# A change to a kernel

A Trainium2 kernel in Tile for eight cores. Each change is traced through the code before it is run; then its result is given, and at the end why.

## The inputs

From the reference program:

~~~python
kernel_name = 'mk_metaformer_d2_conv_nhwc128_524ca1'
~~~

The reference program's inputs, by name, type and shape, before any split over the cores:

~~~text
x: bfloat16 [4, 64, 64, 128]
L0_conv_w_qkv: bfloat16 [128, 384]
L0_conv_w_out: bfloat16 [128, 128]
L0_conv_b_out: bfloat16 [128]
L0_ffn_W: bfloat16 [128, 128]
L0_ffn_V: bfloat16 [128, 128]
L0_ffn_gamma: bfloat16 [128]
L0_ffn_beta: bfloat16 [128]
L1_conv_in_proj_w: bfloat16 [512, 128]
L1_conv_conv_w: bfloat16 [256, 1, 3, 3]
L1_conv_conv_b: bfloat16 [256]
L1_conv_x_proj_w: bfloat16 [4, 40, 256]
L1_conv_dt_proj_w: bfloat16 [4, 256, 8]
L1_conv_dt_proj_b: bfloat16 [4, 256]
L1_conv_A_logs: bfloat16 [1024, 16]
L1_conv_Ds: bfloat16 [1024]
L1_conv_norm_g: bfloat16 [256]
L1_conv_norm_b: bfloat16 [256]
L1_conv_out_proj_w: bfloat16 [128, 256]
L1_ffn_gate_w: bfloat16 [64, 128]
L1_ffn_gate_b: bfloat16 [64]
L1_ffn_weight1: bfloat16 [64, 129, 512]
L1_ffn_weight2: bfloat16 [64, 513, 128]
~~~

## The kernel

This version passes the check below. Parts that the changes do not touch are left out, as marked.

~~~python
from concourse import mybir, bass
from concourse.libnrt import (
    TRN2_NUM_CORES_PER_NODE,
    PhysicalAddress,
    get_dma_mask_from_physical,
    logical_to_physical_core_id,
)
from concourse.masks import make_identity
DBG = False
F32 = mybir.dt.float32
BF = mybir.dt.bfloat16
ACT = mybir.ActivationFunctionType
ALU = mybir.AluOpType
AX = mybir.AxisListType
NODE = TRN2_NUM_CORES_PER_NODE
GROUPS = [list(range(8))]
L = 4096
H = 2048
NJ = 8
KROW = [0, 2, 1, 3]
SCORE_MAX = 60.0
GAIN_MAX = 1.1
def input_shard_spec():
    return {
        "x": (("core_a", "core_b"), None, None, None),
        "L1_ffn_weight1": (("core_a", "core_b", "hbm"), None, None),
        "L1_ffn_weight2": (("core_a", "core_b", "hbm"), None, None),
    }
def _phys(node_id_4):
    return [logical_to_physical_core_id(lg, node_id_4, trn_type="TRN2") for lg in range(NODE)]
def _engines(ps, pd, taken, count):
    free = get_dma_mask_from_physical(ps, pd) & ~taken
    mine = [e for e in range(16) if free >> e & 1][:count]
    assert len(mine) == count, (ps, pd, taken)
    return sum(1 << e for e in mine)
def exchange(tc, sends, outs, n_wait, stream=None):
    nc = tc.nc
    arms_alike = _phys(0) == _phys(1)
# ... lines 39 to 66 left out
def kernel(tc, ins, outs):
    nc = tc.nc
    V, S, G, T = nc.vector, nc.scalar, nc.gpsimd, nc.tensor
# ... lines 70 to 73 left out
    def dump(name, ap):
        if not DBG:
            return
        d = nc.dram_tensor("dbg_" + name, list(ap.shape), ap.dtype)
        nc.sync.dma_start(out=d[tuple(slice(None) for _ in ap.shape)], in_=ap)
    from contextlib import ExitStack
    es = ExitStack()
    with es:
# ... lines 82 to 84 left out
        def use_ln_exp(after):
            with tc.issue_after(after.ins):
                S.preload_act_table_set("natural_log_exp_and_others")
        identf = cst.tile([128, 128], F32, name="identf")
        make_identity(nc, identf[:])
        ident = cst.tile([128, 128], BF, name="ident")
        V.tensor_copy(ident[:], identf[:])
        jm = cst.tile([128, 128], BF, name="jm")
        V.memset(jm[:], 1.0 / 128)
        cen = cst.tile([128, 128], BF, name="cen")
        V.tensor_scalar(cen[:], identf[:], -1.0 / 128, None, ALU.add)
        jm2 = cst.tile([128, 128], BF, name="jm2")
        V.memset(jm2[:], 1.0 / 256)
        jn2 = cst.tile([128, 128], BF, name="jn2")
        V.memset(jn2[:], -1.0 / 256)
        cen2 = cst.tile([128, 128], BF, name="cen2")
        V.tensor_scalar(cen2[:], identf[:], -1.0 / 256, None, ALU.add)
        ones = cst.tile([128, 128], BF, name="ones")
        V.memset(ones[:], 1.0)
        onef = cst.tile([128, 1], F32, name="onef")
        V.memset(onef[:], 1.0)
        eps5 = cst.tile([128, 1], F32, name="eps5")
        V.memset(eps5[:], 1e-5)
        eps6 = cst.tile([128, 1], F32, name="eps6")
        V.memset(eps6[:], 1e-6)
        def load(name, shape, src, eng=None, dtype=BF):
            t = wts.tile(shape, dtype, name=name)
            (eng or nc.sync).dma_start(out=t[:], in_=src)
            return t
        big = es.enter_context(tc.sbuf_pool(name="big", bufs=1))
        yf2 = big.tile([128, 2, H], BF, name="yf2")
        yf = yf2[:]
        x2own = big.tile([128, H], BF, name="x2own")
        sz = [big.tile([128, H], BF, name=f"sz{b}") for b in range(2)]
        ysb = big.tile([128, 2, H], BF, name="ysb")
        es12 = es.enter_context(ExitStack())
        bx1 = es12.enter_context(tc.sbuf_pool(name="bx1", bufs=1))
        x1 = bx1.tile([128, 2, H], BF, name="x1")
        x1own = bx1.tile([128, H], BF, name="x1own")
        xT = bx1.tile([128, H], BF, name="xT")
        xtok = bx1.tile([128, 32, 128], BF, name="xtok")
# ... lines 126 to 130 left out
        hm2 = cst.tile([128, 2], F32, name="hm2")
        V.memset(hm2[:, 0:1], -30000.0)
        V.memset(hm2[:, 1:2], 0.0)
        hmask = cst.tile([128, 1], F32, name="hmask")
# ... lines 135 to 144 left out
        win_n = wts.tile([128, 4, 128], BF, name="win_n")
# ... lines 146 to 149 left out
        cw_b = wts.tile([128, 2, 9], BF, name="cw_b")
# ... lines 151 to 153 left out
        cb_b = wts.tile([128, 2], BF, name="cb_b")
# ... lines 155 to 157 left out
        wbc_n = wts.tile([128, 2, 128], BF, name="wbc_n")
        wr_n = wts.tile([32, 2, 128], BF, name="wr_n")
# ... lines 160 to 163 left out
        wdt_n = wts.tile([128, 4, 4, 8], BF, name="wdt_n")
        V.memset(wdt_n[:], 0.0)
        dtb_b = wts.tile([128, 4], BF, name="dtb_b")
        alog_b = wts.tile([128, 4, 16], BF, name="alog_b")
        ds_b = wts.tile([128, 4], BF, name="ds_b")
# ... lines 169 to 181 left out
        w1b_n = wts.tile([32, 128], BF, name="w1b_n")
        for e in range(8):
            nc.sync.dma_start(out=w1b_n[4 * e:4 * e + 4, :], in_=ins["L1_ffn_weight1"][e, 128, :].rearrange("(c p) -> c p", p=128))
        w1b = wts.tile([128, 32], F32, name="w1b")
        w2b_n = load("w2b_n", [8, 128], ins["L1_ffn_weight2"][:, 512, :])
        w2b = wts.tile([128, 8], F32, name="w2b")
        def tofp(name, src, shape):
            t = wts.tile(shape, F32, name=name)
            V.tensor_copy(t[:], src)
            return t
# ... lines 192 to 200 left out
        Am = wts.tile([128, 4, 16], F32, name="Am")
        dgc = wts.tile([128, 2, 9, 128], BF, name="dgc")
        for b in range(2):
            for t in range(9):
                G.tensor_scalar(dgc[:, b, t, :], ident[:], cwf[:, b, t:t + 1], None, ALU.mult)
        sel = wts.tile([64, 4, 128], BF, name="sel")
        G.memset(sel[:], 1.0)
# ... lines 208 to 210 left out
        WT = wts.tile([128, 128], BF, name="WT")
        VT = wts.tile([128, 128], BF, name="VT")
        winT = wts.tile([128, 4, 128], BF, name="winT")
        wbcT = wts.tile([128, 2, 128], BF, name="wbcT")
        wrT = wts.tile([128, 2, 32], BF, name="wrT")
        wdtT = wts.tile([32, 4, 128], BF, name="wdtT")
        woT = wts.tile([128, 2, 128], BF, name="woT")
        gwT = wts.tile([128, 64], BF, name="gwT")
        sD = wts.tile([128, 1], F32, name="sD")
        dgD = wts.tile([128, 128], BF, name="dgD")
        def ln_cm(pool, ps, src, dst, n, eps):
            for c0 in range(0, n, 512):
                w = min(512, n - c0)
                sl = slice(c0, c0 + w)
                pc = ps.tile([128, 512], F32, name="pc", tag="b")
                T.matmul(pc[:, :w], cen[:], src[:, sl], start=True, stop=True)
                sq = pool.tile([128, 512], BF, name="sq", bufs=2)
                S.activation(sq[:, :w], pc[:, :w], ACT.Square)
                pv = ps.tile([128, 512], F32, name="pv", tag="b")
                T.matmul(pv[:, :w], jm[:], sq[:, :w], start=True, stop=True)
                lnv = pool.tile([128, 512], F32, name="lnv", bufs=2)
# ... lines 232 to 234 left out
        with ExitStack() as st:
            p1 = st.enter_context(tc.sbuf_pool(name="p1", bufs=1))
            QT = p1.tile([128, H], BF, name="QT")
            KT = p1.tile([128, L], BF, name="KT")
            Vt = p1.tile([128, 32, 128], BF, name="Vt")
            xnt = p1.tile([128, 32, 128], BF, name="xnt")
            xn = p1.tile([128, L], BF, name="xn")
            ps = st.enter_context(tc.psum_pool(name="psA", bufs=1))
            pb = st.enter_context(tc.sbuf_pool(name="p1b", bufs=1))
            def slot():
                return ps.tile([128, 2, 512], F32, name="sp", bufs=3)
            mv = p1.tile([128, 32, 2], F32, name="mv")
            nr = p1.tile([128, 32, 2], F32, name="nr")
            gram = ps.tile([128, 512], F32, name="av")
            for g in range(4):
                gs = slice(8 * g, 8 * g + 8)
                for j in range(8 * g, 8 * g + 8):
                    bs6 = p1.tile([128, 6], F32, name="bs6", bufs=8)
# ... lines 253 to 268 left out
            gs_ = p1.tile([128, 128], BF, name="gs_")
            V.tensor_copy(gs_[:], gram[:, 0:128])
            gw = ps.tile([128, 512], F32, name="den")
            T.matmul(gw[:, 0:256], gs_[:], wqkv[:, 0:256], start=True, stop=True)
            gp = p1.tile([128, 256], BF, name="gp")
# ... lines 274 to 276 left out
            qn = p1.tile([128, 2], F32, name="qn")
            V.tensor_scalar(qn[:], gw[:, 256:258], 1e-24, None, ALU.max)
            S.activation(qn[:], qn[:], ACT.Ln)
            S.activation(qn[:], qn[:], ACT.Exp, scale=-0.5)
            ksc = p1.tile([128, 1], F32, name="ksc")
            V.tensor_scalar(ksc[:], qn[:, 0:1], qn[:, 1:2], 10.0, ALU.mult, ALU.mult)
            def make_q(c):
                sl = slice(512 * c, 512 * c + 512)
                pq = slot()
                T.matmul(pq[:, 0, :], wqkv[:, 0:128], xn[:, sl], start=True, stop=True)
                V.tensor_scalar(QT[:, sl], pq[:, 0, :], ksc[:], None, ALU.mult)
            def make_kv(c):
                sl = slice(512 * c, 512 * c + 512)
                pk = slot()
                T.matmul(pk[:, 0, :], wqkv[:, 128:256], xn[:, sl], start=True, stop=True)
                for j in range(4):
                    T.matmul(pk[:, 1, 128 * j:128 * j + 128], xn[:, 512 * c + 128 * j:512 * c + 128 * j + 128], wqkv[:, 256:384], start=True, stop=True)
                V.tensor_copy(KT[:, sl], pk[:, 0, :])
                V.tensor_copy(Vt[:, 4 * c:4 * c + 4, :], pk[:, 1, :].rearrange("p (a b) -> p a b", a=4))
# ... lines 296 to 298 left out
            def make_xT(i):
                pt = slot()
                for j in range(8):
                    T.matmul(pt[:, j // 4, 128 * (j % 4):128 * (j % 4) + 128], xtok[:, 8 * i + j, :], ident[:], start=True, stop=True)
                V.tensor_copy(xT[:, 1024 * i:1024 * i + 1024], pt[:].rearrange("p a b -> p (a b)"))
            def trs(lst):
                pt = slot()
                for i, (dst, src, np_, nf) in enumerate(lst):
                    T.matmul(pt[:nf, i // 4, 128 * (i % 4):128 * (i % 4) + np_], src, ident[:np_, :np_], start=True, stop=True)
                for i, (dst, src, np_, nf) in enumerate(lst):
                    V.tensor_copy(dst, pt[:nf, i // 4, 128 * (i % 4):128 * (i % 4) + np_])
# ... lines 310 to 319 left out
            def rest():
                S.activation(Am[:], alog_b[:], ACT.Exp)
                V.tensor_scalar(Am[:], Am[:], -1.0, None, ALU.mult)
                V.tensor_reduce(sD[:], ds_b[:], AX.X, ALU.add)
                V.tensor_scalar(dgD[:], ident[:], sD[:], None, ALU.mult)
            extra[(1, 20)] = rest
            flags = p1.tile([128, 2], F32, name="flags")
            flagi = wts.tile([1, 2], mybir.dt.int32, name="flagi")
            def guard():
                mx = p1.tile([128, 2], F32, name="mx")
                V.tensor_reduce(mx[:, 0:1], QT[:], AX.X, ALU.max, apply_absolute_value=True)
                V.tensor_reduce(mx[:, 1:2], KT[:], AX.X, ALU.max, apply_absolute_value=True)
                bd = p1.tile([128, 2], F32, name="bd")
# ... lines 333 to 336 left out
                bh = p1.tile([128, 2, 128], F32, name="bh")
                V.tensor_scalar(bh[:, 0, :], identf[:], bd[:, 0:1], None, ALU.mult)
                V.tensor_scalar(bh[:, 1, :], identf[:], bd[:, 1:2], None, ALU.mult)
                T.matmul(pt[0:1, 1, 0:256], onef[:, 0:1], bh[:].rearrange("p a b -> p (a b)"), start=True, stop=True)
                hsum = p1.tile([1, 8], F32, name="hsum")
                V.tensor_reduce(hsum[:, 0:4], pt[0:1, 1, 0:128].rearrange("p (h d) -> p h d", h=4), AX.X, ALU.add)
                V.tensor_reduce(hsum[:, 4:5], hsum[:, 0:4], AX.X, ALU.max)
                V.tensor_reduce(hsum[:, 5:6], pt[0:1, 1, 128:256], AX.X, ALU.max)
                V.tensor_scalar(hsum[:, 6:7], hsum[:, 4:5], SCORE_MAX, None, ALU.is_gt)
                V.tensor_scalar(hsum[:, 7:8], hsum[:, 5:6], GAIN_MAX, None, ALU.is_gt)
                V.tensor_copy(flagi[:], hsum[:, 6:8])
            extra[(2, 4)] = guard
            def attend(qsl, qt, score_bias, x):
                av = ps.tile([128, 512], F32, name="av")
                den = ps.tile([128, 512], F32, name="den")
                pend = []
                def flush(n_keep):
                    while len(pend) > n_keep:
                        kc, hp, pp, first, last = pend.pop(0)
                        for j in range(2):
                            h = 2 * hp + j
                            hs = slice(32 * h, 32 * h + 32)
                            h2 = (h + 2) % 4
                            T.matmul(av[hs, :], Vt[:, kc, hs], pp[:, j, :], start=first, stop=last, tile_position=(0, 32 * h))
                            T.matmul(den[32 * h2:32 * h2 + 32, :], ones[:, 0:32], pp[:, j, :], start=first, stop=last, tile_position=(0, 32 * h2))
                for kc in range(32):
                    ksl = slice(128 * kc, 128 * kc + 128)
                    x(kc)
                    sps = [slot(), slot()]
                    for h in range(4):
                        hs = slice(32 * h, 32 * h + 32)
                        T.matmul(sps[h // 2][:, h % 2, :], KT[hs, ksl], qt[hs, :], start=True, stop=score_bias is None)
                    if score_bias is not None:
                        for h in range(4):
                            hs = slice(32 * h, 32 * h + 32)
                            T.matmul(sps[h // 2][:, h % 2, :], ones[hs, :], score_bias[hs, :], start=False, stop=True)
                    flush(0)
                    for hp in range(2):
                        pp = pb.tile([128, 2, 512], BF, name="pp", bufs=5)
# ... lines 376 to 379 left out
                avs = pb.tile([128, 512], F32, name="avs", bufs=2)
                dns = pb.tile([128, 512], F32, name="dns", bufs=2)
# ... lines 382 to 385 left out
                o = pb.tile([128, 512], BF, name="o", bufs=2)
                V.tensor_tensor(o[:], avs[:], dns[:], ALU.mult)
                return o
            def project(qsl, o):
                sp = slot()
                T.matmul(sp[:, 0, :], wout[:], o[:], start=True, stop=True)
                V.scalar_tensor_tensor(x1own[:, qsl], sp[:, 0, :], bout[:], xT[:, qsl], ALU.add, ALU.add)
            with tc.manual_schedule(engines={mybir.EngineType.PE}):
                for qc in range(4):
                    qsl = slice(512 * qc, 512 * qc + 512)
                    o = attend(qsl, QT[:, qsl], None, lambda kc: extra.get((qc, kc), lambda: None)())
                    if qc < 3:
                        extra[(qc + 1, 3)] = lambda qsl=qsl, o=o: project(qsl, o)
# ... lines 399 to 401 left out
            with tc.If(bad_score == 1):
                Mneg = pb.tile([128, H], BF, name="Mneg")
                nmx = pb.tile([128, 128], BF, name="nmx")
                V.memset(nmx[:], 0.0)
                with tc.For_i(0, H, 128) as q0:
                    qb1 = pb.tile([128, 128], BF, name="qb1")
                    V.tensor_copy(qb1[:], QT[:, bass.ds(q0, 128)])
                    hm = pb.tile([128, 4, 8], F32, name="hm")
                    for h in range(4):
                        hs = slice(32 * h, 32 * h + 32)
                        for c in range(4):
                            sp = slot()
                            for j in range(2):
                                T.matmul(sp[:, j, :], qb1[hs, :], KT[hs, 1024 * c + 512 * j:1024 * c + 512 * j + 512], start=True, stop=True)
                            V.tensor_reduce(hm[:, h, 2 * c:2 * c + 2], sp[:], AX.X, ALU.max)
                    hx = pb.tile([128, 4], F32, name="hx")
                    V.tensor_reduce(hx[:], hm[:], AX.X, ALU.max)
                    V.tensor_scalar(nmx[:].rearrange("p (h d) -> p h d", d=32)[:, :, 0], hx[:], -1.0, None, ALU.mult)
                    sp = slot()
                    T.matmul(sp[:, 0, 0:128], nmx[:], ident[:], start=True, stop=True)
                    V.tensor_copy(Mneg[:, bass.ds(q0, 128)], sp[:, 0, 0:128])
                with tc.For_i(0, H, 512) as q0:
                    qb5 = pb.tile([128, 512], BF, name="qb5")
                    V.tensor_copy(qb5[:], QT[:, bass.ds(q0, 512)])
                    mb5 = pb.tile([128, 512], BF, name="mb5")
                    V.tensor_copy(mb5[:], Mneg[:, bass.ds(q0, 512)])
                    project(bass.ds(q0, 512), attend(bass.ds(q0, 512), qb5[:], mb5[:], lambda kc: None))
        def pair_ag(me):
            b, h = me - me % 2, me % 2
            return [(b + p, x1own[:], x1[:, h, :], 8) for p in range(2)]
# ... lines 432 to 434 left out
        NC = NJ + H
        with tc.sbuf_pool(name="p2", bufs=1) as p2:
            stat = p2.tile([128, 2], F32, name="stat")
            stats = p2.tile([128, 8, 2], F32, name="stats")
            wx = p2.tile([128, NC], BF, name="wx")
            wxn = p2.tile([128, NC], BF, name="wxn")
            hal = p2.tile([128, NJ], BF, name="hal")
            with tc.psum_pool(name="ps2", bufs=8) as ps, tc.sbuf_pool(name="p2a", bufs=1) as pa_:
                tn = pa_.tile([128, H], BF, name="tn")
                ln_cm(pa_, ps, x1own, tn, H, eps5)
                bst = pa_.tile([128, 4, 6], F32, name="bst")
                for c in range(4):
                    pw = ps.tile([128, 512], F32, name="pw", tag="b")
# ... lines 448 to 451 left out
                m2 = pa_.tile([128, 1], F32, name="m2")
                V.tensor_tensor(m2[:], stat[:, 0:1], stat[:, 0:1], ALU.mult)
                V.tensor_tensor(stat[:, 1:2], stat[:, 1:2], m2[:], ALU.add)
                th = pa_.tile([128, NJ], BF, name="th")
                ln_cm(pa_, ps, x1[:, 0, H - NJ:H], th, NJ, eps5)
                pw = ps.tile([128, 512], F32, name="pw", tag="b")
# ... lines 458 to 463 left out
            tot = p2.tile([128, 2], F32, name="tot")
            V.tensor_reduce(tot[:], stats[:].rearrange("p r f -> p f r"), AX.X, ALU.add)
            V.tensor_scalar(tot[:], tot[:], 0.125, None, ALU.mult)
            mm = p2.tile([128, 4], F32, name="mm")
            V.tensor_tensor(mm[:, 0:1], tot[:, 0:1], tot[:, 0:1], ALU.mult)
            V.tensor_tensor(mm[:, 1:2], tot[:, 1:2], mm[:, 0:1], ALU.subtract)
            V.tensor_scalar(mm[:, 1:2], mm[:, 1:2], 0.0, None, ALU.max)
            S.activation(mm[:, 1:2], mm[:, 1:2], ACT.Ln, bias=eps5[:])
            S.activation(mm[:, 1:2], mm[:, 1:2], ACT.Exp, scale=-0.5)
# ... lines 473 to 475 left out
            V.tensor_scalar(wxn[:], wx[:], mm[:, 2:3], mm[:, 3:4], ALU.mult, ALU.add)
            V.tensor_scalar(wxn[:, 0:NJ], wxn[:, 0:NJ], hmask[:], None, ALU.add)
            ya = p2.tile([128, NC + 2], BF, name="ya")
            yb = p2.tile([128, NC + 2], BF, name="yb")
# ... lines 480 to 482 left out
            with tc.psum_pool(name="psR", bufs=8) as ps:
                cuts = [(0, NJ + 512)] + [(NJ + 512 * c, NJ + 512 * c + 512) for c in range(1, 4)]
                for it in range(NJ):
                    src, dst = (ya, yb) if it % 2 == 0 else (yb, ya)
                    for lo, hi in [(0, NJ)] + [(NJ + 512 * c, NJ + 512 * c + 512) for c in range(4)]:
                        pr = ps.tile([128, 512], F32, name="pr")
# ... lines 489 to 493 left out
            with tc.If(bad_gain == 1):
                with tc.psum_pool(name="psF", bufs=4) as ps, tc.sbuf_pool(name="pF", bufs=1) as pf_:
                    tn = pf_.tile([128, L], BF, name="tn")
                    ln_cm(pf_, ps, x1f, tn, L, eps5)
                    wxf = pf_.tile([128, L], F32, name="wxf")
                    for c in range(8):
                        pw = ps.tile([128, 512], F32, name="pw", tag="b")
                        T.matmul(pw[:], WT[:], tn[:, 512 * c:512 * c + 512], start=True, stop=True)
                        V.tensor_scalar(wxf[:, 512 * c:512 * c + 512], pw[:], mm[:, 2:3], mm[:, 3:4], ALU.mult, ALU.add)
                    yfull = pf_.tile([128, L], BF, name="yfull")
                    ycol = pf_.tile([128, 1], BF, name="ycol")
                    V.memset(ycol[:], 0.0)
                    with tc.For_i(0, L, 32) as t0:
                        wc = pf_.tile([128, 32], F32, name="wc")
                        V.tensor_copy(wc[:], wxf[:, bass.ds(t0, 32)])
                        yc = pf_.tile([128, 32], BF, name="yc")
                        for j in range(32):
                            pr = ps.tile([128, 512], F32, name="pr", tag="b")
                            T.matmul(pr[:, 0:1], VT[:], ycol[:] if j == 0 else yc[:, j - 1:j], start=True, stop=True)
                            S.activation(yc[:, j:j + 1], pr[:, 0:1], ACT.Sigmoid, bias=wc[:, j:j + 1])
                        V.tensor_copy(ycol[:], yc[:, 31:32])
                        V.tensor_copy(yfull[:, bass.ds(t0, 32)], yc[:])
                    V.tensor_copy(yown[:, 1 + NJ:1 + NC], yfull[:, bass.ds(half * H, H)])
                    last = S.activation(ycol[:], ycol[:], ACT.Copy)
                    use_ln_exp(last)
            V.tensor_tensor(x2own[:], x1own[:], yown[:, 1 + NJ:1 + NC], ALU.add)
        es12.close()
        bcd = nc.dram_tensor("bcd", [128, 2, H], BF)
        HC = H // 2
        with ExitStack() as st:
            p3 = st.enter_context(tc.sbuf_pool(name="p3", bufs=1))
            dts = [p3.tile([128, 2, H], BF, name=f"dt{k}") for k in range(4)]
            xcd = [p3.tile([128, 2, H], BF, name=f"xcd{i}") for i in range(2)]
            cbp = p3.tile([64, H], BF, name="cbp")
            def seq(t, odd, c):
                if odd:
                    return t.rearrange("p a (w g) -> p g a w", g=32)[:, 4 * c:4 * c + 4, :, :]
                return t.rearrange("p a j -> p j a")[:, 256 * c:256 * c + 256, :]
            def tok(t, odd):
                if odd:
                    return t.rearrange("p (g a w) -> p g a w", g=4, a=2)
                return t.rearrange("p (j a) -> p j a", a=2)
            with tc.psum_pool(name="ps3", bufs=8) as ps, tc.sbuf_pool(name="p3a", bufs=1) as pa_:
                xn3own = pa_.tile([128, H], BF, name="xn3own")
                xn3t = pa_.tile([128, 2, H], BF, name="xn3t")
                ln_cm(pa_, ps, x2own, xn3own, H, eps6)
                def pair_xn(me):
                    b, h = me - me % 2, me % 2
                    return [(b + p, xn3own[:], xn3t[:, h, :], 8) for p in range(2)]
                exchange(tc, pair_xn, [xn3t[:]], 16)
                xn3 = xn3t[:].rearrange("p a b -> p (a b)")
                xc1 = pa_.tile([128, L], BF, name="xc1")
                pads = [pa_.tile([128, 66, 66], BF, name=f"pad{b}") for b in range(2)]
                for b in range(2):
                    for e in (0, 65):
                        G.memset(pads[b][:, e:e + 1, :], 0.0)
                        G.memset(pads[b][:, :, e:e + 1], 0.0)
                for b in (1, 0):
                    for c in range(8):
                        pi = ps.tile([128, 512], F32, name="pi", tag="b")
                        T.matmul(pi[:], winT[:, b, :], xn3[:, 512 * c:512 * c + 512], start=True, stop=True)
                        if c % 2:
                            V.tensor_copy(pads[b][:, 1 + 8 * c:9 + 8 * c, 1:65], pi[:].rearrange("p (a b) -> p a b", a=8))
                        else:
                            S.activation(pads[b][:, 1 + 8 * c:9 + 8 * c, 1:65], pi[:].rearrange("p (a b) -> p a b", a=8), ACT.Copy)
                for b in (1, 0):
                    for c in range(8):
                        pi = ps.tile([128, 512], F32, name="pcv", tag="b")
                        for t in range(9):
                            dy, dx = t // 3, t % 3
                            T.matmul(pi[:], dgc[:, b, t, :], pads[b][:, 8 * c + dy:8 * c + dy + 8, dx:dx + 64], start=t == 0, stop=t == 8)
                        if b:
                            S.activation(xc1[:, 512 * c:512 * c + 512], pi[:], ACT.Silu, bias=cbf[:, b:b + 1])
                        else:
                            for o in range(2):
                                S.activation(seq(xcd[o][:], o, c), tok(pi[:], o), ACT.Silu, bias=cbf[:, b:b + 1])
                BCs = pa_.tile([128, 2, H], BF, name="BCs")
                dr = pa_.tile([32, L], BF, name="dr")
                for c in range(8):
                    sl = slice(512 * c, 512 * c + 512)
                    xcv = seq(xcd[0][:], 0, c)
                    pi = ps.tile([128, 512], F32, name="pbc", tag="b")
                    T.matmul(pi[:], wbcT[:, 1, :], xc1[:, sl], start=True, stop=False)
                    T.matmul(pi[:], wbcT[:, 0, :], xcv, start=False, stop=True)
                    S.activation(seq(BCs[0:64], 0, c), tok(pi[0:64, :], 0), ACT.Copy)
                    V.tensor_copy(seq(BCs[64:128], 1, c), tok(pi[64:128, :], 1))
                    pd = ps.tile([128, 512], F32, name="pdr", tag="b")
                    T.matmul(pd[:32, :], wrT[:, 1, :], xc1[:, sl], start=True, stop=False)
                    T.matmul(pd[:32, :], wrT[:, 0, :], xcv, start=False, stop=True)
                    V.tensor_copy(dr[:, sl], pd[:32, :])
                nc.sync.dma_start(out=bcd[:, :, :], in_=BCs[:])
                csh = pa_.tile([64, 2, H], BF, name="csh")
                for k in range(4):
                    for i in range(2):
                        r0 = 32 * KROW[k] + 16 * i
                        nc.scalar.dma_start(out=csh[16 * k:16 * k + 16, i, :], in_=bcd[r0:r0 + 16, k // 2, :])
                V.tensor_tensor(cbp[:], csh[:, 0, :], csh[:, 1, :], ALU.mult)
                for b in range(2):
                    for c in range(4):
                        sl = slice(512 * c, 512 * c + 512)
                        pz = ps.tile([128, 512], F32, name="pz", tag="b")
                        T.matmul(pz[:], winT[:, 2 + b, :], xn3own[:, sl], start=True, stop=True)
                        S.activation(sz[b][:, sl], pz[:], ACT.Silu)
                for k in (0, 2, 1, 3):
                    for c in range(8):
                        sl = slice(512 * c, 512 * c + 512)
                        pd = ps.tile([128, 512], F32, name="pdt", tag="b")
                        T.matmul(pd[:], wdtT[:, k, :], dr[:, sl], start=True, stop=True)
                        last = S.activation(seq(dts[k][:], k % 2, c), tok(pd[:], k % 2), ACT.Softplus, bias=dtbf[:, k:k + 1])
                use_ln_exp(last)
            with tc.psum_pool(name="psY", bufs=1) as ps, tc.sbuf_pool(name="p3b", bufs=1) as pb:
                yflat = ysb[:].rearrange("p a b -> p (a b)")
                carr = pb.tile([128, 16], BF, name="carr")
                per_k, units = {}, []
                for k in (0, 2, 1, 3):
                    for i, hf in enumerate((0, 1) if k < 2 else (1, 0)):
                        for n in range(16):
                            units.append(dict(k=k, i=i, hf=hf, n=n, fwd=k < 2, fp=k // 2, sp=1 - k // 2, js=slice(HC * hf, HC * hf + HC)))
                def prepare(k):
                    dtu = pb.tile([128, 2, H], BF, name="dtu", bufs=2)
                    V.tensor_tensor(dtu[:], dts[k][:], xcd[k % 2][:], ALU.mult)
                    dS = pb.tile([128, H], BF, name="dS", bufs=1)
                    V.tensor_tensor(dS[:], dts[k][:, 0, :], dts[k][:, 1, :], ALU.add)
                    ek = pb.tile([128, H], BF, name="ek", bufs=1)
                    for c in range(2):
                        pe = ps.tile([128, HC], F32, name="pb", bufs=2)
                        for j in range(2):
                            cs = slice(HC * c + 512 * j, HC * c + 512 * j + 512)
                            T.matmul(pe[:, 512 * j:512 * j + 512], sel[:, k, :], cbp[:, cs], start=True, stop=True)
                        V.tensor_tensor(ek[:, HC * c:HC * c + HC], pe[:], dtu[:, k // 2, HC * c:HC * c + HC], ALU.mult)
                    per_k[k] = (dtu, dS, ek)
                def zero(u):
                    k, n, js, sp, fp = u["k"], u["n"], u["js"], u["sp"], u["fp"]
                    if k not in per_k:
                        prepare(k)
                    dtu, dS, ek = per_k[k]
                    r = 32 * KROW[k] + n
                    Bb = pb.tile([128, 2, HC], BF, name="Bb", bufs=3)
                    Cb = pb.tile([128, 2, HC], BF, name="Cb", bufs=4)
                    nc.sync.dma_start(out=Bb[:], in_=bcd[r:r + 1, :, js].to_broadcast([128, 2, HC]))
                    nc.sync.dma_start(out=Cb[:], in_=bcd[r + 16:r + 17, :, js].to_broadcast([128, 2, HC]))
                    ap = pb.tile([128, HC], F32, name="ap", bufs=3)
                    S.activation(ap[:], dS[:, js], ACT.Exp, scale=Am[:, k, n:n + 1])
                    a2 = pb.tile([128, 2, HC], BF, name="a2", bufs=4)
                    S.activation(a2[:], dts[k][:, :, js], ACT.Exp, scale=Am[:, k, n:n + 1])
                    u.update(Cb=Cb, Bb=Bb, ap=ap, a2=a2)
                def first(u, idx):
                    k, n, js, sp, fp = u["k"], u["n"], u["js"], u["sp"], u["fp"]
                    dtu, Bb, a2 = per_k[k][0], u["Bb"], u["a2"]
                    b2 = pb.tile([128, 2, HC], BF, name="b2", bufs=2)
                    V.tensor_tensor(b2[:], dtu[:, :, js], Bb[:], ALU.mult)
                    m1 = pb.tile([128, HC], BF, name="m1", bufs=2)
                    (G if idx % 5 == 2 else V).tensor_tensor(m1[:], a2[:, sp, :], b2[:, fp, :], ALU.mult)
                    pq = ps.tile([128, HC], F32, name="pb", bufs=2)
                    for src, st_, en in ((b2[:, sp, :], True, False), (m1[:], False, True)):
                        for j in range(2):
                            cs = slice(512 * j, 512 * j + 512)
                            T.matmul(pq[:, cs], ident[:], src[:, cs], start=st_, stop=en)
                    u["pq"] = pq
                def second(u):
                    n, sp, fp, fwd, i = u["n"], u["sp"], u["fp"], u["fwd"], u["i"]
                    gh = pb.tile([128, 2, HC + 4], BF, name="gh", bufs=2)
                    cc = 1 if fwd else HC + 2
                    if i == 0:
                        V.memset(gh[:, sp, cc:cc + 1], 0.0)
                    else:
                        V.tensor_copy(gh[:, sp, cc:cc + 1], carr[:, n:n + 1])
                    init = 0.0 if i == 0 else carr[:, n:n + 1]
                    hs = gh[:, sp, 2:HC + 2]
                    ap, pq = u["ap"], u["pq"]
                    if fwd:
                        V.tensor_tensor_scan(hs, ap[:], pq[:], init, ALU.mult, ALU.add)
                    else:
                        V.tensor_tensor_scan(hs[:, ::-1], ap[:, ::-1], pq[:, ::-1], init, ALU.mult, ALU.add)
                    if i == 0:
                        e = HC + 1 if fwd else 2
                        V.tensor_copy(carr[:, n:n + 1], gh[:, sp, e:e + 1])
                    p0 = 1 if fwd else 3
                    V.tensor_tensor(gh[:, fp, 2:HC + 2], u["a2"][:, fp, :], gh[:, sp, p0:p0 + HC], ALU.mult)
                    q2 = pb.tile([128, 2, HC], BF, name="q2", bufs=2)
                    G.tensor_tensor(q2[:], gh[:, :, 2:HC + 2], u["Cb"][:], ALU.mult)
                    u["q2"] = q2
                state = {}
                def third(u):
                    k, n, hf, js, fp, q2 = u["k"], u["n"], u["hf"], u["js"], u["fp"], u["q2"]
                    if k % 2:
                        yv = yflat.rearrange("p (g a w) -> p a w g", a=2, w=64)[:, :, 32 * hf:32 * hf + 32, :]
                    else:
                        yv = yflat.rearrange("p (j a) -> p a j", a=2)[:, :, js]
                    if n == 0:
                        yp = state["yp"] = ps.tile([128, 2, HC], F32, name="yp")
                        ek = per_k[k][2]
                        for a in range(2):
                            for j in range(2):
                                cs = slice(512 * j, 512 * j + 512)
                                lo = HC * hf + 512 * j
                                if k == 0:
                                    T.matmul(yp[:, a, cs], dgD[:], xcd[0][:, a, lo:lo + 512], start=True, stop=False)
                                elif k % 2:
                                    T.matmul(yp[:, a, cs], ident[:], yv[:, a, 16 * j:16 * j + 16, :], start=True, stop=False)
                                else:
                                    T.matmul(yp[:, a, cs], ident[:], yv[:, a, cs], start=True, stop=False)
                                if a == fp:
                                    T.matmul(yp[:, a, cs], ident[:], ek[:, lo:lo + 512], start=False, stop=False)
                    yp = state["yp"]
                    for a in range(2):
                        for j in range(2):
                            cs = slice(512 * j, 512 * j + 512)
                            T.matmul(yp[:, a, cs], ident[:], q2[:, a, cs], start=False, stop=n == 15)
                    if n == 15:
                        if k % 2:
                            S.activation(yv, yp[:].rearrange("p a (w g) -> p a w g", g=32), ACT.Copy)
                        else:
                            S.activation(yv, yp[:], ACT.Copy)
                E = mybir.EngineType
                with tc.manual_schedule(engines={E.PE, E.DVE, E.Pool, E.Activation}):
                    N = len(units)
                    for t in range(N + 3):
                        if t < N:
                            zero(units[t])
                        if 0 <= t - 1 < N:
                            first(units[t - 1], t - 1)
                        if 0 <= t - 2 < N:
                            second(units[t - 2])
                        if 0 <= t - 3 < N:
                            third(units[t - 3])
        dump("y", ysb[:])
        def pair_a2a(me):
            b, h = me - me % 2, me % 2
            return [(b + p, ysb[:, p, :], yf[:, h, :], 8) for p in range(2)]
        exchange(tc, pair_a2a, [yf], 16)
        with ExitStack() as st:
            p4 = st.enter_context(tc.sbuf_pool(name="p4", bufs=1))
            w1 = p4.tile([128, 8, 512], BF, name="w1")
            nc.sync.dma_start(out=w1[:], in_=ins["L1_ffn_weight1"][:, 0:128, :].rearrange("e d h -> d e h"))
            w2 = p4.tile([128, 8, 4, 128], BF, name="w2")
            for e in range(8):
                nc.sync.dma_start(out=w2[:, e], in_=ins["L1_ffn_weight2"][e, 0:512, :].rearrange("(c p) o -> p c o", p=128))
            x3 = p4.tile([128, H], BF, name="x3")
            tn4 = p4.tile([128, H], BF, name="tn4")
            lg = p4.tile([64, H], F32, name="lg")
            ostage = p4.tile([128, 16, 128], BF, name="ostage")
            with tc.psum_pool(name="ps4", bufs=8) as ps, tc.sbuf_pool(name="p4a", bufs=1) as pa_:
                for c in range(4):
                    sl = slice(512 * c, 512 * c + 512)
                    pcs, sqs = [], []
                    for b in range(2):
                        pc = ps.tile([128, 512], F32, name="pc", tag="b")
                        T.matmul(pc[:], cen2[:], yf[:, b, sl], start=True, stop=False)
                        T.matmul(pc[:], jn2[:], yf[:, 1 - b, sl], start=False, stop=True)
                        sq = pa_.tile([128, 512], BF, name="sq4", bufs=4)
                        S.activation(sq[:], pc[:], ACT.Square)
                        pcs.append(pc)
                        sqs.append(sq)
                    pv = ps.tile([128, 512], F32, name="pv", tag="b")
                    T.matmul(pv[:], jm2[:], sqs[0][:], start=True, stop=False)
                    T.matmul(pv[:], jm2[:], sqs[1][:], start=False, stop=True)
                    lnv = pa_.tile([128, 512], F32, name="lnv", bufs=2)
                    S.activation(lnv[:], pv[:], ACT.Ln, bias=eps5[:])
                    S.activation(lnv[:], lnv[:], ACT.Exp, scale=-0.5)
                    po = ps.tile([128, 512], F32, name="po", tag="b")
                    for b in range(2):
                        yn = pa_.tile([128, 512], BF, name="yn", bufs=2)
                        V.tensor_tensor(yn[:], pcs[b][:], lnv[:], ALU.mult)
                        V.tensor_scalar(yn[:], yn[:], ngf[:, b:b + 1], nbf[:, b:b + 1], ALU.mult, ALU.add)
                        V.tensor_tensor(yn[:], yn[:], sz[b][:, sl], ALU.mult)
                        T.matmul(po[:], woT[:, b, :], yn[:], start=b == 0, stop=b == 1)
                    V.tensor_tensor(x3[:, sl], po[:], x2own[:, sl], ALU.add)
                ln_cm(pa_, ps, x3, tn4, H, eps5)
                for c in range(4):
                    sl = slice(512 * c, 512 * c + 512)
                    pg = ps.tile([128, 512], F32, name="pg", tag="b")
                    T.matmul(pg[:64, :], gwT[:], tn4[:, sl], start=True, stop=True)
                    V.tensor_scalar(lg[:, sl], pg[:64, :], gbf[:], None, ALU.add)
            dump("x3", x3[:])
            st8 = p4.tile([64, 9], F32, name="st8")
            V.max(st8[:, 0:8], lg[:])
            nm = p4.tile([64, 1], F32, name="nm")
            V.tensor_scalar(nm[:], st8[:, 0:1], -1.0, None, ALU.mult)
            ex = p4.tile([64, H], F32, name="ex")
            S.activation(ex[:], lg[:], ACT.Exp, bias=nm[:], accum_out=st8[:, 8:9])
            sts = p4.tile([64, 2, 9], F32, name="sts")
            def pair_st(me):
                b, h = me - me % 2, me % 2
                return [(b + p, st8[:], sts[:, h, :], 4) for p in range(2)]
            exchange(tc, pair_st, [sts[:]], 8)
            gm = p4.tile([64, 16], F32, name="gm")
            V.tensor_copy(gm[:].rearrange("p (a b) -> p a b", a=2), sts[:, :, 0:8])
            g8 = p4.tile([64, 8], F32, name="g8")
            V.max(g8[:], gm[:])
            dm = p4.tile([64, 3], F32, name="dm")
            V.tensor_scalar(dm[:, 0:2], sts[:, :, 0], g8[:, 0:1], None, ALU.subtract)
            V.tensor_scalar(dm[:, 2:3], st8[:, 0:1], g8[:, 0:1], None, ALU.subtract)
            S.activation(dm[:], dm[:], ACT.Exp)
            t2 = p4.tile([64, 2], F32, name="t2")
            V.tensor_tensor(t2[:], dm[:, 0:2], sts[:, :, 8], ALU.mult)
            tt = p4.tile([64, 1], F32, name="tt")
            V.tensor_reduce(tt[:], t2[:], AX.X, ALU.add)
            V.reciprocal(tt[:], tt[:])
            V.tensor_tensor(tt[:], tt[:], dm[:, 2:3], ALU.mult)
            PT = p4.tile([64, H], BF, name="PT")
            V.tensor_scalar(lg[:], lg[:], g8[:, 7:8], tt[:], ALU.is_ge, ALU.mult)
            V.tensor_tensor(PT[:], lg[:], ex[:], ALU.mult)
            pooled = p4.tile([128, 64], BF, name="pooled")
            pin = p4.tile([128, 8, 8], BF, name="pin")
            with tc.psum_pool(name="ps5", bufs=1) as ps, tc.sbuf_pool(name="p5a", bufs=1) as pa_:
                pp = ps.tile([128, 64], F32, name="pp")
                for j in range(16):
                    js = slice(128 * j, 128 * j + 128)
                    pt = ps.tile([128, 192], F32, name="pt", bufs=3)
                    T.matmul(pt[:, 0:128], tn4[:, js], ident[:], start=True, stop=True)
                    T.matmul(pt[:, 128:192], PT[:, js], ident[:64, :64], start=True, stop=True)
                    tk = pa_.tile([128, 192], BF, name="tk", bufs=3)
                    if j % 2:
                        V.tensor_copy(tk[:], pt[:])
                    else:
                        S.activation(tk[:], pt[:], ACT.Copy)
                    T.matmul(pp[:], tk[:, 0:128], tk[:, 128:192], start=j == 0, stop=j == 15)
                V.tensor_copy(pooled[:], pp[:])
                with tc.collective(replica_groups=GROUPS, shared_outs=[pin[:]], sems=1) as cc:
                    (recv,) = cc.sems
                    inc = cc.remote_dma_broadcast_einops(pin[:], pooled[:].rearrange("p (s e) -> p s e", s=8), remote_sem=recv, rearrange="R p S e -> S p R e")
                    cc.wait_inc(recv, inc, acquire=[pin[:]])
                pl = p4.tile([128, 8, 4], BF, name="pl")
                pv_ = pin[:].rearrange("p (b h) e -> p h e b", h=2)
                V.tensor_tensor(pl[:], pv_[:, 0], pv_[:, 1], ALU.add)
                ph = ps.tile([128, 8, 4, 4], F32, name="ph")
                for e in range(8):
                    for c in range(4):
                        T.matmul(ph[:, e, c, :], w1[:, e, 128 * c:128 * c + 128], pl[:, e, :], start=True, stop=True)
                hb = p4.tile([128, 32, 4], F32, name="hb")
                V.tensor_tensor(hb[:], ph[:].rearrange("p e c b -> p (e c) b"), w1b[:].unsqueeze(2).to_broadcast([128, 32, 4]), ALU.add)
                hg = p4.tile([128, 8, 4, 4], BF, name="hg")
                S.activation(hg[:].rearrange("p e c b -> p (e c) b"), hb[:], ACT.Gelu)
                po = ps.tile([128, 8, 4], F32, name="po")
                for e in range(8):
                    for c in range(4):
                        T.matmul(po[:, e, :], w2[:, e, c, :], hg[:, e, c, :], start=c == 0, stop=c == 3)
                oS = p4.tile([128, 8, 8], BF, name="oS")
# ... lines 833 to 835 left out
                oR = p4.tile([128, 8, 8], BF, name="oR")
# ... lines 837 to 840 left out
                pe = ps.tile([64, 128], F32, name="pe")
                T.matmul(pe[:], oR[:].rearrange("p r e -> p (r e)"), ident[:], start=True, stop=True)
                oE = p4.tile([64, 128], BF, name="oE")
                V.tensor_copy(oE[:], pe[:])
            with tc.psum_pool(name="ps6", bufs=4) as ps:
                for g in range(4):
                    pf = ps.tile([128, 4, 128], F32, name="pf")
# ... lines 848 to 855 left out
            oall = p4.tile([128, 8, 16, 128], BF, name="oall")
            def gather(me):
                return [(0, ostage[:], oall[:, me, :, :], 4)]
# ... lines 859 to 865 left out
~~~

## The check

Each version is built for the chip and then run in the instruction-level simulator with its race detector on. The run must end, and the outputs must be finite and agree with the reference within bounds. A version can fail by a data race, a semaphore race, a deadlock, NaN or inf, wrong values, a read of memory that it has not written, or a refusal by the build. The simulator fills memory that was never written with NaN and refuses most reads of bytes that still belong to an earlier tile. Tile gives a tile its slot at its first write; tiles of one tag take their slots in the order in which the code first writes them, while other ready work may be reordered; a deadlock over slots is found when the kernel is built.

## Change 1, to the kernel above

~~~diff
--- before.py
+++ after.py
@@ -614,6 +614,9 @@
                     V.tensor_tensor(dtu[:], dts[k][:], xcd[k % 2][:], ALU.mult)
                     dS = pb.tile([128, H], BF, name="dS", bufs=1)
                     V.tensor_tensor(dS[:], dts[k][:, 0, :], dts[k][:, 1, :], ALU.add)
+                    per_k[k] = [dtu, dS, None]
+                def prepare_ek(k):
+                    dtu = per_k[k][0]
                     ek = pb.tile([128, H], BF, name="ek", bufs=1)
                     for c in range(2):
                         pe = ps.tile([128, HC], F32, name="pb", bufs=2)
@@ -621,7 +624,7 @@
                             cs = slice(HC * c + 512 * j, HC * c + 512 * j + 512)
                             T.matmul(pe[:, 512 * j:512 * j + 512], sel[:, k, :], cbp[:, cs], start=True, stop=True)
                         V.tensor_tensor(ek[:, HC * c:HC * c + HC], pe[:], dtu[:, k // 2, HC * c:HC * c + HC], ALU.mult)
-                    per_k[k] = (dtu, dS, ek)
+                    per_k[k][2] = ek
                 def zero(u):
                     k, n, js, sp, fp = u["k"], u["n"], u["js"], u["sp"], u["fp"]
                     if k not in per_k:
@@ -637,11 +640,14 @@
                     a2 = pb.tile([128, 2, HC], BF, name="a2", bufs=4)
                     S.activation(a2[:], dts[k][:, :, js], ACT.Exp, scale=Am[:, k, n:n + 1])
                     u.update(Cb=Cb, Bb=Bb, ap=ap, a2=a2)
-                def first(u, idx):
+                def first(u):
                     k, n, js, sp, fp = u["k"], u["n"], u["js"], u["sp"], u["fp"]
                     dtu, Bb, a2 = per_k[k][0], u["Bb"], u["a2"]
                     b2 = pb.tile([128, 2, HC], BF, name="b2", bufs=2)
                     V.tensor_tensor(b2[:], dtu[:, :, js], Bb[:], ALU.mult)
+                    u["b2"] = b2
+                def blend(u, idx):
+                    sp, fp, a2, b2 = u["sp"], u["fp"], u["a2"], u["b2"]
                     m1 = pb.tile([128, HC], BF, name="m1", bufs=2)
                     (G if idx % 5 == 2 else V).tensor_tensor(m1[:], a2[:, sp, :], b2[:, fp, :], ALU.mult)
                     pq = ps.tile([128, HC], F32, name="pb", bufs=2)
@@ -665,6 +671,9 @@
                         V.tensor_tensor_scan(hs, ap[:], pq[:], init, ALU.mult, ALU.add)
                     else:
                         V.tensor_tensor_scan(hs[:, ::-1], ap[:, ::-1], pq[:, ::-1], init, ALU.mult, ALU.add)
+                    u["gh"] = gh
+                def post(u):
+                    n, sp, fp, fwd, i, gh = u["n"], u["sp"], u["fp"], u["fwd"], u["i"], u["gh"]
                     if i == 0:
                         e = HC + 1 if fwd else 2
                         V.tensor_copy(carr[:, n:n + 1], gh[:, sp, e:e + 1])
@@ -708,13 +717,19 @@
                 E = mybir.EngineType
                 with tc.manual_schedule(engines={E.PE, E.DVE, E.Pool, E.Activation}):
                     N = len(units)
-                    for t in range(N + 3):
-                        if t < N:
-                            zero(units[t])
-                        if 0 <= t - 1 < N:
-                            first(units[t - 1], t - 1)
+                    for t in range(-1, N + 3):
+                        if t + 1 < N:
+                            zero(units[t + 1])
                         if 0 <= t - 2 < N:
                             second(units[t - 2])
+                        if t + 1 < N and per_k[units[t + 1]["k"]][2] is None:
+                            prepare_ek(units[t + 1]["k"])
+                        if 0 <= t < N:
+                            first(units[t])
+                        if 0 <= t - 2 < N:
+                            post(units[t - 2])
+                        if 0 <= t < N:
+                            blend(units[t], t)
                         if 0 <= t - 3 < N:
                             third(units[t - 3])
         dump("y", ysb[:])
~~~

### Trace

1. Hunks in the diff's order.
 - `prepare`: keeps the `dtu` (2 bufs) and `dS` (1 buf) writes and stores `per_k[k] = [dtu, dS, None]`. New `prepare_ek` holds `ek` (1 buf) and two `pe` tiles of PSUM tag `pb` (2 bufs).
 - End of `prepare_ek`: `per_k[k][2] = ek`.
 - `first`: now only writes `b2` (2 bufs). New `blend` holds `m1` (2 bufs) and `pq` (tag `pb`).
 - `second`: ends after the scan with `u["gh"] = gh`. New `post` holds the `carr` copy, the product into `gh` and `q2`.
 - Driver: `t` runs from -1 to N+2 with order zero(t+1), second(t-2), prepare_ek, first(t), post(t-2), blend(t), third(t-3).

2. Trips. N = 4·2·16 = 128.
 - t=-1: zero(0) and prepare_ek(0) only.
 - t=0: zero(1), first(0), blend(0).
 - t=2: zero(3), second(0), first(2), post(0), blend(2).
 - t=3: third(0) joins.
 - t=126: no zero; first and blend of 127.
 - t=129: second and post of 127, third(126).
 - t=130: third(127).
 Every unit passes each stage once. `blend(units[t], t)` gives the same unit number to `idx % 5` as the old `first(units[t - 1], t - 1)`.

3. Names. `post` unpacks `n, sp, fp, fwd, i, gh` and uses `u["a2"]`, `u["Cb"]`. `blend` unpacks `sp, fp, a2, b2`; `u["b2"]` is set in first(t) just before. `third` reads `per_k[k][2]`; for unit 0 that is at t=3, `ek` having been set at t=-1. For k=2 (unit 32) `ek` is set at t=31 and read at t=35. `per_k[units[t + 1]["k"]]` exists because zero(t+1) ran `prepare` first. No name is missing.

4. `Cb` and `a2`, 4 slots each. zero(t+1) writes t+1 while t, t-1 and t-2 are still to be read in `post` and `blend`: four live. The slot comes from t-3, whose last readers are in post(t-3) at trip t-1. The lead grew by one, but the count still fits.

5. `Bb`, 3 slots: written at trip u-1, read in first(u) at trip u, so two live. `b2` and `m1` of t-2 end with the PE matmuls of blend(t-2). `gh` of t-4 ends with the GpSimd read in post(t-4) at trip t-2. `q2` of t-2 takes the slot of t-4, read by third(t-4) at trip t-1. All fit.

6. `ap`, 3 slots: does zero(t+1) still find one? Before, zero(t) had ap t-1 and t-2 live beside its own. Now zero(t+1) finds t, t-1 and t-2 live, and ap[t-2] is read by the scan of second(t-2), which stands later in the same trip. At t=2: ap[0], ap[1], ap[2] fill the slots and ap[3] must have that of ap[0]. So the ScalarE Exp for ap[3] stalls until the scan of unit 0 has read ap[0]. This is an allocation ahead of its freeing reader and could be a cycle.

7. Does that scan depend on anything at or after ap[t+1] on ScalarE? `V.tensor_tensor_scan(hs, ap[:], pq[:], ...)` needs ap[t-2] (trip t-3), pq[t-2] (PE, blend at trip t-2), `carr` and a `gh` slot freed at trip t-2. Ahead of it on VectorE stand the rest of trip t-1, which reads a2 up to t-1, and at a change of k the `dtu` and `dS` writes. None reads ap[t+1] or a2[t+1]. ScalarE waits for VectorE, and VectorE for older work only. Moving the scan ahead of the Exp gives a valid order that keeps every engine's own order.
 The release of ap[t-2] must count the later scan. Whether `manual_schedule` fixes more than each engine's order is not printed; its argument is a set of engines, and nothing printed ties one engine's position to another's. The stall costs time and closes no cycle on the printed lines.

8. Change of k, t=31: `dS` has one slot. Its last old reader is the Exp of ap[31] (trip 30), which waits for scan(28), earlier on VectorE at trip 30. The new `dS` is written next, ap[32] reads it, and ap[32] also waits for scan(29), which follows `dS` on VectorE. No loop. `dtu` of k=2 takes the second slot; at t=63 `dtu` of k=1 takes the slot of k=0, whose last reader was first(31). `ek`'s old value is last read by third(16) at t=19, and `prepare_ek(2)` writes at t=31.

9. PSUM tag `pb`, two slots of two banks; `yp` takes four, eight in all, unchanged. Ordinary trip: second(t-2) frees pq[t-2], then blend(t) writes pq[t] beside pq[t-1]: two live.
 At t=31, pq[30] is live until scan(30) at t=32. scan(29) frees one slot, pe0 takes it, and the first `ek` product frees it.
 Must pe1 then take pq[30]'s slot? By strict rotation that would be a cycle, as `ek` precedes scan(30) on VectorE. The old code decides it: at its trip 32, `prepare` ran with pq[30] live and its scan later on VectorE, so pe1 there also had to reuse pe0's slot. Slots therefore come from whatever is free. pe1 reuses pe0's slot, and pq[31] takes it after the second product. At t=-1 both slots are empty.

10. PSUM flags and banks. Each `pq` half still gets `start=True` from the `b2` term and then the `m1` term, one group per 512-column bank. The Trainium skill's PSUM page says the first matmul's flag clears its whole 2 KiB bank; each j has its own bank, so no group clears another. `pe` has single matmuls. Accesses of TensorE and VectorE to one reused bank are ordered by the slot release.

11. `carr`. post(u) with i=0 writes column n after its scan; second(u+16) reads it 16 trips later. The next k overwrites column n in post(u+32), after second(u+16). The `memset` or copy into `gh[:, sp, cc:cc + 1]` stays in `second`, and the shifted read `p0` stays after the scan in `post`, so no unwritten column is read. first(t) between scan and `post` touches only `dtu`, `Bb` and `b2`.

12. GpSimd: for t % 5 == 2 its order is now q2(t-2), then m1(t). q2 needs `gh` from the preceding VectorE product; m1 needs `b2`, also earlier. The Trainium skill's GPSIMD page warns that consecutive Pool instructions are no barrier between cores, but m1 does not read q2. Operands are still SBUF only.

13. `third`: t=18 closes `yp` with n=15 and ScalarE copies it; t=19 takes `yp` anew. At t=18 the ScalarE order is ap[19], a2[19], then the copy. ap[19] waits for scan(16), which does not need `yp`. The PE work of blend(19) precedes third(16), so it does not wait for that copy either. No cycle.

14. Weighing. No changed arithmetic, no added buffer, no unordered access and no unwritten read was found. The riskiest new access is the Exp writing ap[t+1] into the slot of ap[t-2] before the scan in code order; step 7 closes it because `V.tensor_tensor_scan(hs, ap[:], pq[:], ...)` needs only older work. If that closing were wrong, the first failure would be a slot deadlock at build. The forecast is a pass.

Verdict before the run: it passes the check (chance of passing: 82 in 100).

### Result

The version passed the check.

## Why change 1 passed

A near version deadlocked:

~~~text
concourse.bass_interp.DeadlockException: Deadlock detected!
Tile pb_6863 (needed by I-6864, InstMatmult from kernel.py::622) is waiting for a slot of tag 'pb' (without tag= or offset=, a tile's tag is its name) of pool 'psY' (bufs=2); all of that tag's slots are held by pb_6822, pb_6849.
Tile Cb_6899 (needed by I-6901, InstDMACopy from kernel.py::634) is waiting for a slot of tag 'Cb' (without tag= or offset=, a tile's tag is its name) of pool 'p3b' (bufs=4); all of that tag's slots are held by Cb_6778, Cb_6805, Cb_6832, Cb_6872.
[cut]
~~~

From that version to this one:

~~~diff
--- before.py
+++ after.py
@@ -615,4 +615,7 @@
                     dS = pb.tile([128, H], BF, name="dS", bufs=1)
                     V.tensor_tensor(dS[:], dts[k][:, 0, :], dts[k][:, 1, :], ALU.add)
+                    per_k[k] = [dtu, dS, None]
+                def prepare_ek(k):
+                    dtu = per_k[k][0]
                     ek = pb.tile([128, H], BF, name="ek", bufs=1)
                     for c in range(2):
@@ -622,5 +625,5 @@
                             T.matmul(pe[:, 512 * j:512 * j + 512], sel[:, k, :], cbp[:, cs], start=True, stop=True)
                         V.tensor_tensor(ek[:, HC * c:HC * c + HC], pe[:], dtu[:, k // 2, HC * c:HC * c + HC], ALU.mult)
-                    per_k[k] = (dtu, dS, ek)
+                    per_k[k][2] = ek
                 def zero(u):
                     k, n, js, sp, fp = u["k"], u["n"], u["js"], u["sp"], u["fp"]
@@ -720,4 +723,6 @@
                         if 0 <= t - 2 < N:
                             second(units[t - 2])
+                        if t + 1 < N and per_k[units[t + 1]["k"]][2] is None:
+                            prepare_ek(units[t + 1]["k"])
                         if 0 <= t < N:
                             first(units[t])
~~~

The narrowest place is PSUM tag `pb`, `bufs=2`, at a change of k. In the near version `prepare`, run by zero(t+1), still held the `ek` matmuls, ahead of `second(units[t - 2])`. At t=31, pq[29] and pq[30] were both unread and filled both slots. The first `pe` needed a slot that scan(29) would be the first to free, but scan(29) stood behind the `ek` product on VectorE, which `manual_schedule` keeps in code order, and that product waits for `pe`.

The message agrees: pb_6863 is for the `InstMatmult` of line 622, the matmul into `pe` with which the diff's second hunk begins. It waits on pb_6822 and pb_6849, which lie 27 apart like the `Cb` tiles of ordinary trips; at the first change of k these are pq[29] and pq[30]. Cb_6899 is unit 33's, as the four holders are those of units 29 to 32, and it waits for a slot whose freeing reader is in post(29), behind the same scan.

Here `prepare_ek(units[t + 1]["k"])` follows `second(units[t - 2])`. Scan(29) frees a slot, `pe` 0 takes it, its product frees it for `pe` 1, and then pq[31] follows. In the kernel before the change, trip t ran `first` for unit t-1 only, so when `prepare` ran at its trip 32 only pq[30] was live.

The rule comes from the check's text, the message and the code: a tile gets its slot at its first write, so the reader that frees that slot must not stand, on an ordered engine, behind work that waits for the new tile.

On a chip. No chip run of this version is shown, and a pass in the simulator leaves that open.

The trace in hindsight. The forecast was right. Step 9 decided it: "scan(29) frees one slot, pe0 takes it". Step 2 is false at "t=126: no zero; first and blend of 127": at t=126, t + 1 = 127 < 128, so zero(127) runs with first(126) and blend(126); t=127 is the trip without zero and with first and blend of 127. Nothing later rests on it.

Step 14 ranked the `ap` slot as riskiest; the near run shows `pb` was the closer place. Step 7's reliance on unprinted behaviour of `manual_schedule` and step 9's inference that slots come from whatever is free are doubts the pass settles for the build of this kernel.

To carry over. When a software pipeline gains a trip of lead, recount the live tiles of each tag at irregular trips, and check that the reader that frees each slot does not stand, on a manually ordered engine, behind work that waits for the new tile.
